# A change to a kernel

A Trainium2 kernel in raw Bass. Each change is traced through the code before it is run; then its result is given, and at the end why.

## The kernel

This version passes the check below. Parts that the changes do not touch are left out, as marked.

~~~python
import math
from contextlib import ExitStack
import numpy as np
import concourse.bass as bass
from concourse import mybir
ALU = mybir.AluOpType
ACT = mybir.ActivationFunctionType
AX = mybir.AxisListType
F32 = mybir.dt.float32
F32R = mybir.dt.float32r
U32 = mybir.dt.uint32
P = 128
D = 256
L = 256
KD = D // P
NT = L // P
# ... lines 17 to 24 left out
class Item:
    def __init__(self, turn, slot, per=2):
        self.turn, self.slot, self.per = turn, slot, per
        self.par = slot % 2
    @property
    def half(self):
        return self.turn * (self.per // 2) + self.slot // 2
    def ago(self, n):
        return Item(self.turn + (self.slot - n) // self.per, (self.slot - n) % self.per, self.per)
    def known(self):
        return isinstance(self.turn, int)
    def value(self):
        return self.per * self.turn + self.slot
    def before(self, n):
        return self.known() and self.value() < n
    def count(self, per, done):
        return self.turn * (self.per * per) + (self.slot * per + done)
# ... lines 42 to 50 left out
def run_steps(eng, n, stages, spare=0, per=2, peel=PEEL):
    last = max(lag for _, lag in stages)
    turns = (n - spare - peel) // per
    after = peel + turns * per
# ... lines 55 to 66 left out
def wait_apart(dve, spare, *waits):
    for semaphore, value in waits:
        dve.wait_ge(semaphore, value)
    dve.memset(spare, 0.0)
def split3(eng, out, lhs, rhs, start, stop):
    (lh, ll), (rh, rl) = lhs, rhs
    eng.matmul(out, lh, rh, start=start, stop=False)
    eng.matmul(out, lh, rl, start=False, stop=False)
    return eng.matmul(out, ll, rh, start=False, stop=stop)
def mixer_phase(nc, n_seq, signals, following, xT, x, x1, w_in, w_out, norm_w, conv_w, conv_b, A_log, D_param, dt_bias, masks):
    H, N_STATE, D_CONV, DI = 8, 64, 4, 512
    HD = DI // H
    MI = DI // P
# ... lines 80 to 85 stand in the diff
        def sem(name):
            return signals.take("a_" + name)
        w_stage = sb("w_stage", [P, KD, W_IN])
        w_hi = sb("w_hi", [P, KD, C_DT], F32R)
        w_lo = sb("w_lo", [P, KD, C_DT], F32R)
        wo_stage = sb("wo_stage", [P, MI, D])
        wo_hi = sb("wo_hi", [P, MI, D], F32R)
        wo_lo = sb("wo_lo", [P, MI, D], F32R)
        nw = sb("nw", [P, MI])
        cw = sb("cw", [P, MI, D_CONV])
        cb = sb("cb", [P, MI])
        a_neg = sb("a_neg", [P, H])
        d_b = sb("d_b", [P, H])
        dtb = sb("dtb", [P, H])
        mk = sb("mk", [P, 3, P])
        upto, after, ident = mk[:, 0, :], mk[:, 1, :], mk[:, 2, :]
        spare = sb("spare", [P, 1])
        pow_half = sb("pow_half", [P, NT])
        rms_eps = sb("rms_eps", [P, NT])
        ln_eps = sb("ln_eps", [P, NT])
        xT_f = sb("xT_f", [P, 2, KD, L])
        xT_hi = sb("xT_hi", [P, 2, KD, L], F32R)
        xT_lo = sb("xT_lo", [P, 2, KD, L], F32R)
# ... lines 109 to 117 stand in the diff
        v_na = sb("v_na", [P, NT * H])
# ... lines 119 to 126 stand in the diff
        x_t = sb("x_t", [P, NT, DI])
        xd = sb("xd", [P, NT, DI])
        cx = sb("cx", [P, DI])
        rc = sb("rc", [P, 2 * H])
        t1 = sb("t1", [P, NT, DI])
        off_r = sb("off_r", [P, DI])
        t2 = sb("t2", [P, DI])
        y = sb("y", [P, 2, NT, DI])
        sq = sb("sq", [P, DI])
# ... lines 136 to 140 left out
        res = sb("res", [P, NT, D])
        st = sb("st", [P, NT, 6])
        mv = sb("mv", [P, NT, 2])
# ... lines 144 to 147 left out
        p23 = ctx.enter_context(nc.psum_tensor("a_p23", [P, 2, 512], F32))
        p45 = ctx.enter_context(nc.psum_tensor("a_p45", [P, 2, 512], F32))
        p6 = ctx.enter_context(nc.psum_tensor("a_p6", [P, 512], F32))
        p7 = ctx.enter_context(nc.psum_tensor("a_p7", [P, 512], F32))
        ps_xc = p01[:, :, :].rearrange("p b (m t) -> p (b m) t", m=2)
        ps_yT = p23[:, :, :].rearrange("p b (m t) -> p (b m) t", m=2)
        ps_bc = p6[:, 0:L]
        ps_out = p6[:, :].rearrange("p (c d) -> p c d", c=NT)
# ... lines 156 to 161 stand in the diff
        s_wout = sem("wout")
        s_whi_a = sem("whi_a")
        s_pow = sem("pow")
        s_xT_in = [sem("xT_in0"), sem("xT_in1")]
        s_x_in = [sem("x_in0"), sem("x_in1")]
# ... lines 167 to 180 stand in the diff
        def _(sp):
            sp.dma_start(w_stage[:, :, :], w_in.rearrange("(k p) n -> p k n", p=P)).then_inc(s_w_in, 16)
            sp.dma_start(xT_f[:, 0, :, :], xT[:, :, 0:L]).then_inc(s_xT_in[0], 16)
            sp.dma_start(wo_stage[:, :, :], w_out.rearrange("(k p) n -> p k n", p=P)).then_inc(s_load, 16)
            sp.dma_start(nw[:, :], norm_w).then_inc(s_load, 16)
            sp.dma_start(cw[:, :, :], conv_w).then_inc(s_load, 16)
            sp.dma_start(cb[:, :], conv_b).then_inc(s_load, 16)
            sp.dma_start(a_neg[:, :], A_log.partition_broadcast(P)).then_inc(s_load, 16)
# ... lines 189 to 194 stand in the diff
                    sp.wait_ge(s_xlo, b.ago(2).count(1, 1))
                    sp.wait_ge(s_small, b.ago(2).count(1, 1))
                sp.dma_start(xT_f[:, b.par, :, :], xT[:, :, bass.ds(b.value() * L, L)]).then_inc(s_xT_in[b.par], 16)
            def load_x(b):
                if not b.before(2):
                    sp.wait_ge(s_res, b.ago(2).count(NT, NT))
                sp.dma_start(x_f[:, b.par, :, :], x[bass.ds(b.value() * L, L), :].rearrange("(c p) d -> p c d", p=P)
                             ).then_inc(s_x_in[b.par], 16)
            def store(b):
                sp.wait_ge(s_x1, b.count(NT, NT))
                sp.dma_start(x1[bass.ds(b.value() * L, L), :].rearrange("(c p) d -> p c d", p=P), x1_t[:, b.par, :, :]
# ... lines 206 to 215 left out
        def _(pe):
            def pair(hi, lo, *at):
                return hi[at], lo[at]
            def in_x(b):
# ... lines 220 to 233 left out
            def in_z(b):
# ... lines 235 to 240 left out
                for c in range(NT):
                    for k in range(KD):
                        last = split3(pe, p45[:, c, :],
                                      pair(xT_hi, xT_lo, slice(None), b.par, k, slice(P * c, P * c + P)),
                                      pair(w_hi, w_lo, slice(None), k, slice(C_Z, C_Z + DI)), k == 0, k == KD - 1)
                last.then_inc(s_z, 1)
            def in_bc(b):
                if b.before(1):
                    pe.wait_ge(s_wprep, 3)
                if not b.before(3):
                    pe.wait_ge(s_res, b.ago(3).count(NT, NT))
                elif not b.before(1):
                    pe.wait_ge(s_bcc, b.ago(1).count(1, 1))
                for k in range(KD):
                    last = split3(pe, ps_bc, pair(w_hi, w_lo, slice(None), k, slice(C_BC, C_DT)),
# ... lines 256 to 293 stand in the diff
            def turn_x(b):
                pe.wait_ge(s_sx, b.count(1, 1))
                if b.known() and b.value() == n_seq - 1:
                    pe.wait_ge(s_xt, b.ago(1).count(1, 1))
                else:
                    pe.wait_ge(s_zs, b.ago(-1).count(1, 1))
                for c in range(NT):
                    for m in range(MI):
                        last = pe.transpose(p45[:, c, P * m:P * m + P], sx[:, b.par, m, P * c:P * c + P], ident)
                last.then_inc(s_T, 1)
# ... lines 304 to 319 left out
            def turn_y(b):
# ... lines 321 to 326 left out
            def out(b):
                if b.before(1):
                    pe.wait_ge(s_wout, MI + 2)
                pe.wait_ge(s_ylo, b.count(1, 1))
                if b.known() and b.value() >= n_seq - 2:
                    pe.wait_ge(s_res, b.ago(1).count(NT, NT))
                else:
                    pe.wait_ge(s_bcc, b.ago(-2).count(1, 1))
                for c in range(NT):
                    for m in range(MI):
                        last = split3(pe, ps_out[:, c, :], pair(yT_hi, yT_lo, slice(None), m, slice(P * c, P * c + P)),
# ... lines 338 to 352 stand in the diff
                    act.wait_ge(s_pow, 2)
                else:
                    act.wait_ge(s_conv, b.ago(1).count(12, 12))
                    act.wait_ge(s_sx, b.ago(1).count(1, 1))
                act.activation(xc_pad[:, :, D_CONV - 1:], ps_xc, ACT.Copy).then_inc(s_pad, 1)
                for m in range(MI):
                    last = act.activation(conv[:, m, :], ps_xc[:, m, :], ACT.Identity,
                                          bias=cb[:, m:m + 1], scale=cw[:, m, D_CONV - 1:D_CONV])
                last.then_inc(s_tap, 1)
            def squares(b):
                for c in range(NT):
                    act.wait_ge(s_y, b.count(NT, c + 1))
                    if c:
                        act.wait_ge(s_sq, b.count(NT, c))
                    elif not b.before(1):
                        act.wait_ge(s_sq, b.ago(1).count(NT, NT))
                    if not b.before(2) and c == 0:
# ... lines 370 to 380 stand in the diff
                    act.wait_ge(s_out, b.ago(1).count(1, 1))
                act.activation(yT_hi[:, :, :], ps_yT, ACT.Copy).then_inc(s_yhi, 1)
            def take_bc(b):
                act.wait_ge(s_bc, b.count(1, 1))
                if not b.before(2):
                    act.wait_ge(s_g, b.ago(2).count(1, 1))
                for w in range(2):
                    last = act.activation(bc[:, b.par, w, :], ps_bc[N_STATE * w:N_STATE * w + N_STATE, :], ACT.Copy)
                last.then_inc(s_bcc, 1)
            def exp_rc(b):
                act.wait_ge(s_g, b.count(1, 1))
# ... lines 392 to 396 left out
            def exp_decay(c):
                def run(b):
                    act.wait_ge(s_E, b.count(NT, c + 1))
                    if not b.before(1):
                        act.wait_ge(s_mt, b.ago(1).count(NT, c + 1))
                    act.activation(e_x[:, c, :, :].rearrange("p h t -> p (h t)"),
                                   p23[:, :, :].rearrange("p b t -> p (b t)"), ACT.Exp).then_inc(s_exp, 1)
                return run
            def take_x(b):
                act.wait_ge(s_T, b.count(1, 1))
                if not b.before(1):
                    act.wait_ge(s_Y, b.ago(1).count(NT, NT))
# ... lines 409 to 419 stand in the diff
                act.wait_ge(s_dex, b.count(1, 1))
                if not b.before(1):
# ... lines 422 to 434 stand in the diff
                    dve.tensor_scalar(wo_stage[:, m, :], wo_stage[:, m, :], nw[:, m:m + 1], DI ** 0.5,
                                      ALU.mult, ALU.mult).then_inc(s_wout, 1)
                dve.wait_ge(s_wout, MI)
                dve.tensor_copy(wo_hi[:, :, :], wo_stage[:, :, :]).then_inc(s_wout, 1)
# ... lines 439 to 449 stand in the diff
                        dve.wait_ge(s_tap, b.count(1, 1))
                    for k in range(first, end):
                        for m in range(MI):
                            if k:
                                dve.wait_ge(s_conv, b.count(12, 4 * (k - 1) + m + 1))
                            dve.scalar_tensor_tensor(out=conv[:, m, :], in0=xc_pad[:, m, k:k + L],
# ... lines 456 to 467 stand in the diff
            def bias_dt(b):
                dve.wait_ge(s_small, b.count(1, 1))
                if not b.before(1):
                    dve.wait_ge(s_g, b.ago(1).count(1, 1))
                    dve.wait_ge(s_sp, b.ago(1).count(1, 1))
                dve.tensor_tensor(v_dt[:, :].rearrange("p (c h) -> p c h", c=NT),
                                  ps_dt.rearrange("p (c h) -> p c h", c=NT),
                                  dtb[:, :].unsqueeze(1).to_broadcast([P, NT, H]), ALU.add).then_inc(s_v, 1)
                dve.wait_ge(s_v, b.count(1, 1))
                if not b.before(1):
                    dve.wait_ge(s_dex, b.ago(1).count(1, 1))
                dve.scalar_tensor_tensor(out=v_na[:, :], in0=v_dt[:, :], scalar=-1.0, in1=v_dt[:, :],
                                         op0=ALU.mult, op1=ALU.min).then_inc(s_na, 1)
            def mask_g(b):
                dve.wait_ge(s_g, b.count(1, 1))
                if not b.before(1):
                    dve.wait_ge(s_off, b.ago(1).count(1, 1))
                dve.tensor_copy(g_m[:, 1, :], ps_g[:, 1, :])
                dve.tensor_tensor(g_m[:, 0:3:2, :], ps_g[:, 0:3:2, :], upto.unsqueeze(1).to_broadcast([P, 2, P]),
                                  ALU.mult).then_inc(s_gm, 1)
            def weigh(c):
                def run(b):
                    dve.wait_ge(s_exp, b.count(NT, c + 1))
# ... lines 491 to 517 stand in the diff
                dve.wait_ge(s_x_in[b.par], b.half * 16 + 16)
                if not b.before(1):
                    dve.wait_ge(s_x1, b.ago(1).count(NT, NT))
                for c in range(NT):
                    dve.scalar_tensor_tensor(out=res[:, c, :], in0=ps_out[:, c, :], scalar=rinv[:, b.par, c:c + 1],
                                             in1=x_f[:, b.par, c, :], op0=ALU.mult, op1=ALU.add).then_inc(s_res, 1)
                for c in range(NT):
                    dve.wait_ge(s_res, b.count(NT, c + 1))
                    dve.bn_stats(st[:, c, :], res[:, c, :]).then_inc(s_st, 1)
# ... lines 527 to 537 left out
            def add_d(b):
                dve.wait_ge(s_xd, b.count(1, 1))
                for c in range(NT):
                    dve.wait_ge(s_Y, b.count(NT, c + 1))
                    if not b.before(1):
                        dve.wait_ge(s_y, b.ago(1).count(NT, NT))
                    dve.tensor_tensor(t1[:, c, :], p01[:, c, :], xd[:, c, :], ALU.add).then_inc(s_t1, 1)
                dve.wait_ge(s_off, b.count(1, 1))
                dve.wait_ge(s_rc, b.count(1, 1))
                if not b.before(1):
                    dve.wait_ge(s_t2, b.ago(1).count(1, 1))
# ... lines 549 to 572 stand in the diff
                pool.wait_ge(s_xhi, b.count(1, 1))
                if not b.before(2):
                    pool.wait_ge(s_bc, b.ago(2).count(1, 1))
                pool.tensor_tensor(xT_lo[:, b.par, :, :], xT_f[:, b.par, :, :], xT_hi[:, b.par, :, :].bitcast(F32),
                                   ALU.subtract).then_inc(s_xlo, 1)
            def scale_x(b):
                pool.wait_ge(s_xt, b.count(1, 1))
                pool.wait_ge(s_rc, b.count(1, 1))
                if not b.before(1):
                    pool.wait_ge(s_off, b.ago(1).count(1, 1))
                pool.tensor_tensor(cx[:, :].rearrange("p (h d) -> p h d", h=H),
                                   x_t[:, 0, :].rearrange("p (h d) -> p h d", h=H),
                                   rc[:, H:2 * H].unsqueeze(2).to_broadcast([P, H, HD]), ALU.mult).then_inc(s_cx, 1)
                if not b.before(1):
                    pool.wait_ge(s_t1, b.ago(1).count(NT, NT))
                for c in range(NT):
                    last = pool.tensor_tensor(xd[:, c, :].rearrange("p (h d) -> p h d", h=H),
# ... lines 590 to 604 stand in the diff
                    pool.wait_ge(s_yT, b.ago(2).count(1, 1))
                    pool.wait_ge(s_sq, b.ago(2).count(NT, NT))
                pool.wait_ge(s_zs, b.count(1, 1))
                pool.tensor_tensor(y[:, b.par, 0, :], t1[:, 0, :], zs[:, b.par, 0, :], ALU.mult).then_inc(s_y, 1)
                pool.wait_ge(s_or, b.count(1, 1))
                if not b.before(1):
                    pool.wait_ge(s_y, b.ago(1).count(NT, NT))
                pool.tensor_tensor(t2[:, :], t1[:, 1, :], off_r[:, :], ALU.add).then_inc(s_t2, 1)
                pool.wait_ge(s_t2, b.count(1, 1))
                pool.tensor_tensor(y[:, b.par, 1, :], t2[:, :], zs[:, b.par, 1, :], ALU.mult).then_inc(s_y, 1)
            def inv_rms(b):
# ... lines 616 to 623 left out
            def inv_std(b):
                pool.wait_ge(s_mv, b.count(NT, NT))
                if not b.before(1):
                    pool.wait_ge(s_rs, b.ago(1).count(1, 1))
                pool.tensor_tensor(ve[:, :], mv[:, :, 1], ln_eps[:, :], ALU.add).then_inc(s_ve, 1)
                pool.wait_ge(s_ve, b.count(1, 1))
                if not b.before(1):
                    pool.wait_ge(s_x1, b.ago(1).count(NT, NT))
                pool.tensor_tensor(rstd[:, :], ve[:, :], pow_half[:, 0:NT], ALU.pow).then_inc(s_rs, 1)
            pool.wait_ge(s_load, 16 * N_LOADS)
            pool.wait_ge(s_pow, 4)
            x_low(Item(0, 0))
            def x_low_next(b):
# ... lines 637 to 643 stand in the diff
        self.item, self.v, self.par = item, v, v % 2
    def ago(self, n):
        back = -((self.v - n) // self.PER)
        return Unit(self.item.ago(back), (self.v - n) % self.PER)
    def before(self, n):
        return self.item.known() and self.item.value() * self.PER + self.v < n
    def count(self, per, done):
        return self.item.count(self.PER * per, self.v * per + done)
def by_unit(stages, ahead, after):
# ... lines 653 to 662 left out
class Routing:
    def __init__(self, nc, ctx, n_seq, gate_w, w_parts, slots, lanes):
        def sb(name, shape, dt=F32):
            return ctx.enter_context(nc.sbuf_tensor("r_" + name, shape, dt))
# ... lines 667 to 670 left out
        rows = E * self.region + (E - 1) * L
# ... lines 672 to 679 left out
class AttentionWeights:
# ... lines 681 to 683 left out
    def __init__(self, nc, ctx, signals, wq, bq, wk, bk, wv, bv, wo, bo, masks):
        def sb(name, shape):
            return ctx.enter_context(nc.sbuf_tensor("b_" + name, shape, F32))
# ... lines 687 to 696 left out
        self.rows = self.w_stage[:, 0:2, :].rearrange("p i n -> p (i n)").rearrange("p (e r d) -> p e r d", e=E, r=2)
    def load(self, sp):
        wq, bq, wk, bk, wv, bv, wo, bo, masks = self.sources
# ... lines 700 to 708 left out
class Projections:
    LK, HD, DH = 77, 64, 1024
    MH = DH // P
    def __init__(self, nc, ctx):
        def sb(name, shape, dt=F32):
            return ctx.enter_context(nc.sbuf_tensor("b_" + name, shape, dt))
# ... lines 715 to 720 left out
def keys_values_phase(nc, n_seq, signals, done_with, ctxT, weights, proj, w2, routing, keys, values):
    LK, HD, DH, MH = proj.LK, proj.HD, proj.DH, proj.MH
# ... lines 723 to 728 left out
    with ExitStack() as ctx:
        def sb(name, shape, dt=F32):
            return ctx.enter_context(nc.sbuf_tensor("k_" + name, shape, dt))
        def sem(name):
            return signals.take("k_" + name)
# ... lines 734 to 750 left out
        s_k, s_v, s_kc, s_vc, s_chi, s_clo, s_khi, s_klo, s_vhi, s_vlo, s_ohi, s_ready = (
# ... lines 752 to 875 left out
def attention_phase(nc, n_seq, signals, x1, keys, values, x2, weights, proj, w2, rows_in, routing):
    LK, HD, DH, MH = proj.LK, proj.HD, proj.DH, proj.MH
# ... lines 878 to 881 left out
    with ExitStack() as ctx:
        def sb(name, shape, dt=F32):
            return ctx.enter_context(nc.sbuf_tensor("b_" + name, shape, dt))
        def sem(name):
            return signals.take("b_" + name)
        wq_hi, wq_lo, wo_hi, wo_lo, bq_s, kz = proj.wq_hi, proj.wq_lo, proj.wo_hi, proj.wo_lo, proj.bq_s, proj.kz
        bo_b, ident = weights.bo_b, weights.mk[:, 2, :]
        spare = sb("spare", [P, 1])
# ... lines 890 to 893 left out
        xT_hi = sb("xT_hi", [P, 2, KD, L], F32R)
# ... lines 895 to 907 left out
        res = sb("res", [P, NT, D])
        st = sb("st", [P, NT, 6])
        mv = sb("mv", [P, NT, 2])
# ... lines 911 to 914 left out
        before = sb("before", [P, P], BF16)
# ... lines 916 to 963 left out
        s_x, s_q, s_s, s_pT, s_oT, s_out, s_x2T, s_g, s_rank = (
            sem(n) for n in ("x", "q", "s", "pT", "oT", "out", "x2T", "g", "rank"))
        s_xhi, s_qc, s_exp, s_pTc, s_ohi, s_x2c = (sem(n) for n in ("xhi", "qc", "exp", "pTc", "ohi", "x2c"))
        s_xlo, s_mx, s_sum, s_rec, s_pn, s_olo, s_res, s_st, s_mv, s_x2 = (
            sem(n) for n in ("xlo", "mx", "sum", "rec", "pn", "olo", "res", "st", "mv", "x2"))
        s_xrb, s_ve, s_rs = (sem(n) for n in ("xrb", "ve", "rs"))
# ... lines 970 to 987 left out
        def _(sp):
            def rows(a, b):
# ... lines 990 to 1000 left out
            def load_keys(b):
                if not b.before(2):
                    sp.wait_ge(s_s, b.ago(2).count(4, 4))
                for a in range(2):
                    half = slice(HD * a, HD * a + HD)
# ... lines 1006 to 1034 left out
            run_steps(sp, n_seq, [(load_keys, 0), (load_xa_ahead, 0), (load_values, 0), (load_later, 0), (load_part, 0), (store, 3),
                                  (store_part, 1)],
                      spare=2, peel=8)
# ... lines 1038 to 1047 left out
        def _(pe):
            def turn_x(b):
# ... lines 1050 to 1072 left out
            def scores(u):
# ... lines 1074 to 1132 left out
            def gate(b):
                if b.before(1):
                    pe.wait_ge(s_const, 16 * 3)
                pe.wait_ge(s_x2c, b.count(1, 1))
                for j in range(NT):
                    for k in range(KD):
                        last = pe.matmul(ps_g[:, E * j:E * j + E], x2T[:, j, k, :], gw[:, k, :],
                                         start=(k == 0), stop=(k == KD - 1))
                last.then_inc(s_g, 1)
# ... lines 1142 to 1155 left out
        def _(act):
            def x_high(b):
                act.wait_ge(s_x, b.count(1, 1))
                if not b.before(2):
                    act.wait_ge(s_q, b.ago(2).count(4, 4))
                act.activation(xT_hi[:, b.par, :, :].rearrange("p k t -> p (k t)"), ps_x[:, :], ACT.Copy
                               ).then_inc(s_xhi, 1)
# ... lines 1163 to 1200 left out
        def _(dve):
# ... lines 1202 to 1234 left out
            def residual(b):
# ... lines 1236 to 1376 left out
        def _(pool):
# ... lines 1378 to 1388 left out
            def inv_std(b):
# ... lines 1390 to 1456 left out
def experts_phase(nc, signals, done_with, routing, b1, weights, w2):
    LN_E = 1e-6
    T = L
    n_tiles = routing.n_tiles
    X = 4
    with ExitStack() as ctx:
        def sb(name, shape, dt=F32):
            return ctx.enter_context(nc.sbuf_tensor("c_" + name, shape, dt))
        def sem(name):
            return signals.take("c_" + name)
        ident, rows_b = weights.mk[:, 2, :], weights.rows
        w1 = sb("w1", [P, 2, MF, 2, D], F32R)
        b1_c = sb("b1_c", [P, 2, MF])
        spare = sb("spare", [P, 1])
        pow_half = sb("pow_half", [P, NT])
        xa = sb("xa", [P, X, NT, WIDE])
        xT_hi = sb("xT_hi", [P, 2, KD, T], F32R)
# ... lines 1474 to 1479 left out
        st = sb("st", [P, NT, 6])
        mv = sb("mv", [P, 2, NT, 2])
# ... lines 1482 to 1497 left out
        s_xhi, s_gelu, s_hhi, s_os = (sem(n) for n in ("xhi", "gelu", "hhi", "os"))
        s_xlo, s_hlo, s_y, s_st, s_mv, s_t = (sem(n) for n in ("xlo", "hlo", "y", "st", "mv", "t"))
        s_xb, s_ve, s_rs, s_rw, s_held, s_to, s_part, s_share, s_move = (
# ... lines 1501 to 1541 left out
        def _(pe):
            def turn_x(t):
# ... lines 1544 to 1582 left out
        def _(act):
            def x_high(t):
                act.wait_ge(s_x, t.count(1, 1))
                if not t.before(2):
                    act.wait_ge(s_h, t.ago(2).count(1, 1))
                act.activation(xT_hi[:, t.par, :, :].rearrange("p k t -> p (k t)"), ps_x[t.par][:, :], ACT.Copy
                               ).then_inc(s_xhi, 1)
            def x_high_next(t):
                if not (t.known() and t.value() + 1 >= n_tiles):
                    x_high(t.ago(-1))
# ... lines 1593 to 1608 left out
            def scale_out(t):
# ... lines 1610 to 1613 left out
                for c in range(NT):
                    last = act.activation(o_s[:, t.par, c, :], tt[:, t.par, c, :], ACT.Copy,
                                          scale=rw[:, t.par, c:c + 1])
# ... lines 1617 to 1620 left out
        def _(dve):
# ... lines 1622 to 1629 left out
            def x_low_next(t):
# ... lines 1631 to 1684 left out
        def _(pool):
# ... lines 1686 to 1694 left out
            def scale(t):
# ... lines 1696 to 1717 left out
def finish_phase(nc, n_seq, signals, routing, x2, rows, masks, out):
    LN_EPS = 1e-5
    with ExitStack() as ctx:
        def sb(name, shape, dt=F32):
            return ctx.enter_context(nc.sbuf_tensor("d_" + name, shape, dt))
        def sem(name):
            return signals.take("d_" + name)
        X = 4
        ident = sb("ident", [P, P])
# ... lines 1727 to 1734 left out
        spare = sb("spare", [P, 1])
        st = sb("st", [P, NT, 6])
        mv = sb("mv", [P, 2, NT, 2])
# ... lines 1738 to 1747 left out
        s_w, s_wT, s_b, s_y, s_st, s_mv, s_rs, s_nm, s_ot = (
# ... lines 1749 to 1841 left out
        def _(pool):
            pool.wait_ge(s_one, 2)
            def join(b):
# ... lines 1845 to 1849 left out
            def inv_std(b):
# ... lines 1851 to 1859 left out
def program(nc, n_seq, xT, x, ctxT, a_w_in, a_w_out, a_norm_w, a_conv_w, a_conv_b, a_A_log, a_D_param, a_dt_bias,
            b_wq, b_bq, b_wk, b_bk, b_wv, b_bv, b_wo, b_bo, c_gate_w, c_w, c_b1, c_rows, masks, slots, lanes, out):
    x1 = nc.dram_tensor("x1_scratch", [n_seq * L, D], F32).ap()
# ... lines 1863 to 1923 left out
~~~

## The check

Each version is built for the chip and then run in the instruction-level simulator with its race detector on. The run must end, and the outputs must be finite and agree with the reference within bounds. A version can fail by a data race, a semaphore race, a deadlock, NaN or inf, wrong values, a read of memory that it has not written, or a refusal by the build. The simulator fills memory that was never written with NaN and refuses most reads of bytes that still belong to an earlier tile. The race detector takes semaphore waits and drains, with what follows from them, as order. Queue order serves between TensorE's matmuls and transposes, except in the row-tile case below; on another engine it does not order a compute instruction's write after an earlier compute instruction's read, whatever the distance. It also counts as data races, when nothing orders them, two engines on one PSUM bank and 32-partition quadrant, reads included; two matmuls from different row tiles of one tiling mode into one bank and quadrant; and two Pool instructions in which different Q7 cores both read or both write the same 16 partitions, the cores being counted from each operand's start partition. A wait on an engine's compute instruction covers its earlier compute instructions. Most reads of SBUF or PSUM bytes last written under another tensor's name are refused, padding included.

## Change 1, to the kernel above

~~~diff
--- before.py
+++ after.py
@@ -80,6 +80,7 @@
     C_Z, C_X, C_BC, C_DT = 0, DI, 2 * DI, 2 * DI + 2 * N_STATE
     W_IN = C_DT + H
     RMS_EPS, LN_EPS = 1e-6, 1e-5
+    NEVER = -1e6
     with ExitStack() as ctx:
         def sb(name, shape, dt=F32):
             return ctx.enter_context(nc.sbuf_tensor("a_" + name, shape, dt))
@@ -109,9 +110,7 @@
         x_f = sb("x_f", [P, 2, NT, D])
         xc_pad = sb("xc_pad", [P, MI, L + D_CONV - 1])
         conv = sb("conv", [P, MI, L])
-        conv_t = sb("conv_t", [P, MI, L])
         sx = sb("sx", [P, 2, MI, L])
-        z_t = sb("z_t", [P, NT, DI])
         zs = sb("zs", [P, 2, NT, DI])
         bc = sb("bc", [N_STATE, 2, 2, L])
         v_dt = sb("v_dt", [P, NT * H])
@@ -119,8 +118,19 @@
         v_ex = sb("v_ex", [P, NT * H])
         v_ln = sb("v_ln", [P, NT * H])
         v_sp = sb("v_sp", [P, NT * H])
-        l_dt = sb("l_dt", [P, 2, NT * H])
-        lm = sb("lm", [P, NT, H, P])
+        a_rep = sb("a_rep", [P, NT * H])
+        l_dt = sb("l_dt", [P, 2, 4, NT * H])
+        cum_hi = sb("cum_hi", [4 * NT * H, P], F32R)
+        cum = sb("cum", [4 * NT * H, P], F32R)
+        to_t = sb("to_t", [P, H, P], F32R)
+        to_s = sb("to_s", [P, NT, P], F32R)
+        mk_pair = sb("mk_pair", [P, 2, 3, P])
+        of_head = sb("of_head", [4 * NT * H, H])
+        of_block = sb("of_block", [4 * NT * H, NT])
+        of_part = sb("of_part", [4 * NT * H, 2])
+        sign = sb("sign", [4 * NT * H, 1])
+        to_t_sel = sb("to_t_sel", [4 * NT * H, H])
+        to_s_sel = sb("to_s_sel", [4 * NT * H, NT])
         g_m = sb("g_m", [P, 3, P])
         e_x = sb("e_x", [P, NT, H, P])
         mt = sb("mt", [P, NT, H, P])
@@ -156,6 +166,7 @@
         ps_g = p7[:, 0:3 * P].rearrange("p (g t) -> p g t", g=3)
         ps_dt = p7[:, 3 * P:3 * P + NT * H]
         ps_rc = p7[:, 3 * P + NT * H:3 * P + NT * H + 2 * H]
+        ps_cum = p7[0:4 * NT * H, 0:P]
         s_load = sem("load")
         s_w_in = sem("w_in")
         s_wprep = sem("wprep")
@@ -167,14 +178,15 @@
         s_x1_out = [sem("x1_out0"), sem("x1_out1")]
         s_xc, s_z, s_yT, s_bc, s_small, s_g, s_E, s_T, s_out, s_Y, s_off = (
             sem(n) for n in ("xc", "z", "yT", "bc", "small", "g", "E", "T", "out", "Y", "off"))
-        s_pad, s_tap, s_sq, s_yhi, s_zt, s_bcc, s_rc, s_exp, s_xt, s_ct, s_dex, s_dln = (
-            sem(n) for n in ("pad", "tap", "sq", "yhi", "zt", "bcc", "rc", "exp", "xt", "ct", "dex", "dln"))
-        s_xhi, s_conv, s_ylo, s_zs, s_v, s_na, s_gm, s_mt, s_sx, s_sp, s_l, s_res, s_st, s_mv, s_x1, s_t1, s_or = (
-            sem(n) for n in ("xhi", "conv", "ylo", "zs", "v", "na", "gm", "mt", "sx", "sp", "l", "res", "st",
-                             "mv", "x1", "t1", "or"))
+        s_cum = sem("cum")
+        s_pad, s_tap, s_sq, s_yhi, s_zs, s_bcc, s_rc, s_exp, s_xt, s_sx, s_dex, s_dln, s_xhi, s_chi = (
+            sem(n) for n in ("pad", "tap", "sq", "yhi", "zs", "bcc", "rc", "exp", "xt", "sx", "dex", "dln", "xhi", "chi"))
+        s_conv, s_ylo, s_v, s_na, s_gm, s_mt, s_sp, s_l, s_res, s_st, s_mv, s_x1, s_t1, s_or, s_sel, s_wn, s_to_s = (
+            sem(n) for n in ("conv", "ylo", "v", "na", "gm", "mt", "sp", "l", "res", "st", "mv", "x1", "t1", "or",
+                             "sel", "wn", "to_s"))
         s_xlo, s_cx, s_xd, s_lm, s_t2, s_y, s_ri, s_ve, s_rs = (
             sem(n) for n in ("xlo", "cx", "xd", "lm", "t2", "y", "ri", "ve", "rs"))
-        N_LOADS = 8
+        N_LOADS = 9
         W_PARTS = (slice(C_X, C_X + DI), slice(C_Z, C_Z + DI), slice(C_BC, C_DT))
         block = ctx.enter_context(nc.Block())
         @block.sync
@@ -189,6 +201,7 @@
             sp.dma_start(d_b[:, :], D_param.partition_broadcast(P)).then_inc(s_load, 16)
             sp.dma_start(dtb[:, :], dt_bias.partition_broadcast(P)).then_inc(s_load, 16)
             sp.dma_start(mk[:, :, :], masks).then_inc(s_load, 16)
+            sp.dma_start(mk_pair[P // 2:P, :, :, :], masks.rearrange("(k w) m t -> k w m t", w=2)).then_inc(s_load, 16)
             def load_xT(b):
                 if not b.before(2):
                     sp.wait_ge(s_xhi, b.ago(2).count(1, 1))
@@ -256,38 +269,41 @@
                                   pair(xT_hi, xT_lo, slice(None), b.par, k), k == 0, k == KD - 1)
                 last.then_inc(s_bc, 1)
             def step_size(b):
-                if not b.before(2):
-                    pe.wait_ge(s_or, b.ago(2).count(1, 1))
-                elif b.value() == 1:
-                    pe.wait_ge(s_v, 1)
+                if not b.before(1):
+                    pe.wait_ge(s_wn, b.ago(1).count(1, 1))
                 for c in range(NT):
                     for k in range(KD):
                         last = pe.matmul(ps_dt[:, H * c:H * c + H], xT_f[:, b.par, k, P * c:P * c + P],
                                          w_stage[:, k, C_DT:W_IN], start=(k == 0), stop=(k == KD - 1))
                 last.then_inc(s_small, 1)
             def scores(b):
-                if b.before(1):
-                    pe.wait_ge(s_load, 16 * N_LOADS)
-                if b.known() and b.value() == n_seq - 1:
-                    pe.wait_ge(s_or, b.ago(1).count(1, 1))
+                pe.wait_ge(s_wn, b.count(1, 1))
                 pe.wait_ge(s_bcc, b.count(1, 1))
-                pe.wait_ge(s_l, b.count(1, 1))
                 bT, cT = bc[:, b.par, 0, :], bc[:, b.par, 1, :]
                 pe.matmul(ps_g[:, 0:2, :].rearrange("p g t -> p (g t)"), bT[:, 0:P], cT, start=True, stop=True)
                 pe.matmul(ps_g[:, 2, :], bT[:, P:L], cT[:, P:L], start=True, stop=True)
-                pe.matmul(ps_rc[:, 0:H], upto, l_dt[:, b.par, H:2 * H], start=True, stop=True)
-                pe.matmul(ps_rc[:, H:2 * H], after, l_dt[:, b.par, 0:H], start=True, stop=True).then_inc(s_g, 1)
+                pe.matmul(ps_rc[:, 0:H], upto, l_dt[:, b.par, 0, H:2 * H], start=True, stop=True)
+                pe.matmul(ps_rc[:, H:2 * H], after, l_dt[:, b.par, 0, 0:H], start=True, stop=True).then_inc(s_g, 1)
+            def cumulate(b):
+                if b.before(1):
+                    pe.wait_ge(s_load, 16 * N_LOADS)
+                pe.wait_ge(s_l, b.count(1, 1))
+                if not b.before(1):
+                    pe.wait_ge(s_or, b.ago(1).count(1, 1))
+                pe.matmul(ps_cum, l_dt[:, b.par, :, :].rearrange("p r n -> p (r n)"), upto, start=True, stop=True
+                          ).then_inc(s_cum, 1)
             def decay(c):
                 def run(b):
                     if c == 0:
                         pe.wait_ge(s_lm, b.count(1, 1))
+                        pe.wait_ge(s_to_s, b.count(1, 1))
                         if not b.before(1):
                             pe.wait_ge(s_ylo, b.ago(1).count(1, 1))
                     else:
                         pe.wait_ge(s_exp, b.count(NT, 1))
                     for j in range(2):
-                        last = pe.matmul(p23[:, j, :], after,
-                                         lm[:, c, 4 * j:4 * j + 4, :].rearrange("p h t -> p (h t)"),
+                        last = pe.matmul(p23[:, j, :], to_s[:, c, :],
+                                         to_t[:, 4 * j:4 * j + 4, :].rearrange("p h t -> p (h t)"),
                                          start=True, stop=True)
                     last.then_inc(s_E, 1)
                 return run
@@ -338,15 +354,20 @@
                                       pair(wo_hi, wo_lo, slice(None), m), m == 0, m == MI - 1)
                 last.then_inc(s_out, 1)
             run_steps(pe, n_seq, [
-                (in_x, 0), (turn_y, 2), (in_z, 0), (in_bc, 0), (step_size, 0), (scores, 1), (decay(0), 1), (turn_x, 1),
+                (in_x, 0), (turn_y, 2), (cumulate, 1), (in_z, 0), (in_bc, 0), (step_size, 0), (scores, 1), (decay(0), 1), (turn_x, 1),
                 (decay(1), 1), (out, 2), (mix, 1), (mix_off, 1)])
         @block.scalar
         def _(act):
+            act.wait_ge(s_xT_in[0], 16)
+            act.activation(xT_hi[:, 0, :, :], xT_f[:, 0, :, :], ACT.Copy).then_inc(s_xhi, 1)
             act.wait_ge(s_w_in, 16)
             for part in W_PARTS:
                 act.activation(w_hi[:, :, part], w_stage[:, :, part], ACT.Copy).then_inc(s_whi_a, 1)
             act.wait_ge(s_load, 16 * N_LOADS)
             act.activation(a_neg[:, :], a_neg[:, :], ACT.Exp).then_inc(s_whi_a, 1)
+            def x_high_next(b):
+                if not (b.known() and b.value() + 1 >= n_seq):
+                    x_high(b.ago(-1))
             def take_xc(b):
                 act.wait_ge(s_xc, b.count(1, 1))
                 if b.before(1):
@@ -370,11 +391,11 @@
                         act.wait_ge(s_ri, b.ago(2).count(2, 1))
                     act.activation(sq[:, :], y[:, b.par, c, :], ACT.Square, accum_out=ss[:, b.par, c:c + 1]
                                    ).then_inc(s_sq, 1)
-            def tanh_z(b):
+            def silu_z(b):
                 act.wait_ge(s_z, b.count(1, 1))
-                if not b.before(1):
-                    act.wait_ge(s_zs, b.ago(1).count(1, 1))
-                act.activation(z_t[:, :, :], p45[:, :, :], ACT.Tanh, scale=0.5).then_inc(s_zt, 1)
+                if not b.before(2):
+                    act.wait_ge(s_y, b.ago(2).count(NT, NT))
+                act.activation(zs[:, b.par, :, :], p45[:, :, :], ACT.Silu).then_inc(s_zs, 1)
             def y_high(b):
                 act.wait_ge(s_yT, b.count(1, 1))
                 if not b.before(1):
@@ -409,11 +430,21 @@
                     act.wait_ge(s_xd, b.ago(1).count(1, 1))
                     act.wait_ge(s_cx, b.ago(1).count(1, 1))
                 act.activation(x_t[:, :, :], p45[:, :, :], ACT.Copy).then_inc(s_xt, 1)
-            def tanh_conv(b):
+            def silu_conv(b):
                 act.wait_ge(s_conv, b.count(12, 12))
-                if not b.before(1):
-                    act.wait_ge(s_sx, b.ago(1).count(1, 1))
-                act.activation(conv_t[:, :, :], conv[:, :, :], ACT.Tanh, scale=0.5).then_inc(s_ct, 1)
+                if not b.before(2):
+                    act.wait_ge(s_T, b.ago(2).count(1, 1))
+                act.activation(sx[:, b.par, :, :], conv[:, :, :], ACT.Silu).then_inc(s_sx, 1)
+            def x_high(b):
+                act.wait_ge(s_xT_in[b.par], b.half * 16 + 16)
+                if not b.before(2):
+                    act.wait_ge(s_bc, b.ago(2).count(1, 1))
+                act.activation(xT_hi[:, b.par, :, :], xT_f[:, b.par, :, :], ACT.Copy).then_inc(s_xhi, 1)
+            def cum_high(b):
+                act.wait_ge(s_cum, b.count(1, 1))
+                if not b.before(1):
+                    act.wait_ge(s_wn, b.ago(1).count(1, 1))
+                act.activation(cum_hi[:, :], ps_cum, ACT.Copy).then_inc(s_chi, 1)
             def softplus(b):
                 act.wait_ge(s_na, b.count(1, 1))
                 act.activation(v_ex[:, :], v_na[:, :], ACT.Exp).then_inc(s_dex, 1)
@@ -422,13 +453,13 @@
                     act.wait_ge(s_sp, b.ago(1).count(1, 1))
                 act.activation(v_ln[:, :], v_ex[:, :], ACT.Ln, bias=1.0).then_inc(s_dln, 1)
             run_steps(act, n_seq, [
-                (take_xc, 0), (squares, 2), (y_high, 2), (tanh_z, 0), (take_bc, 0), (exp_decay(0), 1), (exp_rc, 1),
-                (take_x, 1), (exp_decay(1), 1), (tanh_conv, 0), (softplus, 0)])
+                (take_xc, 0), (y_high, 2), (cum_high, 1), (silu_z, 0), (x_high_next, 0), (take_bc, 0), (squares, 2), (exp_decay(0), 1), (exp_rc, 1),
+                (take_x, 1), (exp_decay(1), 1), (silu_conv, 0), (softplus, 0)])
         @block.vector
         def _(dve):
             dve.memset(xc_pad[:, :, :], 0.0).then_inc(s_pow, 1)
             dve.memset(pow_half[:, :], -0.5).then_inc(s_pow, 1)
-            dve.memset(rms_eps[:, :], 16 * DI * RMS_EPS).then_inc(s_pow, 1)
+            dve.memset(rms_eps[:, :], DI * RMS_EPS).then_inc(s_pow, 1)
             dve.memset(ln_eps[:, :], LN_EPS).then_inc(s_pow, 1)
             def prep_out():
                 for m in range(MI):
@@ -439,11 +470,6 @@
                 dve.wait_ge(s_wout, MI + 1)
                 dve.tensor_tensor(wo_lo[:, :, :], wo_stage[:, :, :], wo_hi[:, :, :].bitcast(F32), ALU.subtract
                                   ).then_inc(s_wout, 1)
-            def x_high(b):
-                dve.wait_ge(s_xT_in[b.par], b.half * 16 + 16)
-                if not b.before(2):
-                    dve.wait_ge(s_bc, b.ago(2).count(1, 1))
-                dve.tensor_copy(xT_hi[:, b.par, :, :], xT_f[:, b.par, :, :]).then_inc(s_xhi, 1)
             def taps(first, end):
                 def run(b):
                     if first == 0:
@@ -456,12 +482,6 @@
                                                      scalar=cw[:, m, k:k + 1], in1=conv[:, m, :],
                                                      op0=ALU.mult, op1=ALU.add).then_inc(s_conv, 1)
                 return run
-            def gate(b):
-                dve.wait_ge(s_zt, b.count(1, 1))
-                if not b.before(2):
-                    dve.wait_ge(s_y, b.ago(2).count(NT, NT))
-                dve.scalar_tensor_tensor(out=zs[:, b.par, :, :], in0=z_t[:, :, :], scalar=1.0, in1=p45[:, :, :],
-                                         op0=ALU.add, op1=ALU.mult).then_inc(s_zs, 1)
             def y_low(b):
                 dve.wait_ge(s_yhi, b.count(1, 1))
                 dve.tensor_tensor(yT_lo[:, :, :], ps_yT, yT_hi[:, :, :].bitcast(F32), ALU.subtract).then_inc(s_ylo, 1)
@@ -491,27 +511,37 @@
                     dve.wait_ge(s_gm, b.count(1, 1))
                     if not b.before(1):
                         dve.wait_ge(s_Y, b.ago(1).count(NT, c + 1))
-                    dve.tensor_tensor(mt[:, c, :, :], e_x[:, c, :, :],
-                                      g_m[:, 2 * c, :].unsqueeze(1).to_broadcast([P, H, P]), ALU.mult
-                                      ).then_inc(s_mt, 1)
+                    dve.scalar_tensor_tensor(out=mt[:, c, :, :], in0=e_x[:, c, :, :], scalar=1.0,
+                                             in1=g_m[:, 2 * c, :].unsqueeze(1).to_broadcast([P, H, P]),
+                                             op0=ALU.min, op1=ALU.mult).then_inc(s_mt, 1)
                 return run
-            def silu_conv(b):
-                dve.wait_ge(s_ct, b.count(1, 1))
-                if not b.before(2):
-                    dve.wait_ge(s_T, b.ago(2).count(1, 1))
-                dve.scalar_tensor_tensor(out=sx[:, b.par, :, :], in0=conv_t[:, :, :], scalar=1.0, in1=conv[:, :, :],
-                                         op0=ALU.add, op1=ALU.mult).then_inc(s_sx, 1)
             def log_decay(b):
                 dve.wait_ge(s_dln, b.count(1, 1))
                 dve.scalar_tensor_tensor(out=v_sp[:, :], in0=v_dt[:, :], scalar=0.0, in1=v_ln[:, :],
                                          op0=ALU.max, op1=ALU.add).then_inc(s_sp, 1)
                 dve.wait_ge(s_sp, b.count(1, 1))
                 if not b.before(2):
-                    dve.wait_ge(s_lm, b.ago(2).count(1, 1))
                     dve.wait_ge(s_g, b.ago(2).count(1, 1))
-                dve.tensor_tensor(l_dt[:, b.par, :].rearrange("p (c h) -> p c h", c=NT),
-                                  v_sp[:, :].rearrange("p (c h) -> p c h", c=NT),
-                                  a_neg[:, :].unsqueeze(1).to_broadcast([P, NT, H]), ALU.mult).then_inc(s_l, 1)
+                dve.tensor_tensor(l_dt[:, b.par, :, :], v_sp[:, :].unsqueeze(1).to_broadcast([P, 4, NT * H]),
+                                  a_rep[:, :].unsqueeze(1).to_broadcast([P, 4, NT * H]), ALU.mult).then_inc(s_l, 1)
+            def cum_parts(b):
+                dve.wait_ge(s_chi, b.count(1, 1))
+                if b.before(1):
+                    dve.wait_ge(s_sel, 3)
+                else:
+                    dve.wait_ge(s_lm, b.ago(1).count(1, 1))
+                    dve.wait_ge(s_to_s, b.ago(1).count(1, 1))
+                dve.scalar_tensor_tensor(out=cum[:, :], in0=ps_cum, scalar=of_part[:, 1:2],
+                                         in1=cum_hi[:, :].bitcast(F32), op0=ALU.mult, op1=ALU.subtract
+                                         ).then_inc(s_wn, 1)
+                dve.wait_ge(s_wn, b.count(1, 1))
+                if b.before(1):
+                    dve.wait_ge(s_sel, 10)
+                else:
+                    dve.wait_ge(s_E, b.ago(1).count(NT, NT))
+                dve.tensor_tensor(to_s[32:64, :, :], cum[32:64, :].bitcast(F32).unsqueeze(1).to_broadcast([32, NT, P]),
+                                  to_s_sel[32:64, :].unsqueeze(2).to_broadcast([32, NT, P]), ALU.mult
+                                  ).then_inc(s_to_s, 1)
             def residual(b):
                 dve.wait_ge(s_out, b.count(1, 1))
                 dve.wait_ge(s_ri, b.count(2, 2))
@@ -549,24 +579,47 @@
                 dve.tensor_tensor(off_r[:, :].rearrange("p (h d) -> p h d", h=H),
                                   p7[:, :].rearrange("p (h d) -> p h d", h=H),
                                   rc[:, 0:H].unsqueeze(2).to_broadcast([P, H, HD]), ALU.mult).then_inc(s_or, 1)
-            x_high(Item(0, 0))
             for i, part in enumerate(W_PARTS):
                 dve.wait_ge(s_whi_a, i + 1)
                 dve.tensor_tensor(w_lo[:, :, part], w_stage[:, :, part], w_hi[:, :, part].bitcast(F32), ALU.subtract
                                   ).then_inc(s_wprep, 1)
-            def x_high_next(b):
-                if not (b.known() and b.value() + 1 >= n_seq):
-                    x_high(b.ago(-1))
+            def prep_decay():
+                rows = ident[0:4 * NT * H, 0:4 * NT * H]
+                dve.tensor_reduce(of_head[:, :], rows.rearrange("p (j h) -> p h j", h=H), AX.X, ALU.add
+                                  ).then_inc(s_sel, 1)
+                dve.tensor_reduce(of_block[:, :], rows.rearrange("p (g c h) -> p c g h", c=NT, h=H), AX.XY, ALU.add
+                                  ).then_inc(s_sel, 1)
+                dve.tensor_reduce(of_part[:, :], rows.rearrange("p (u w f) -> p w u f", u=2, w=2), AX.XY, ALU.add
+                                  ).then_inc(s_sel, 1)
+                dve.wait_ge(s_sel, 3)
+                dve.tensor_scalar(sign[:, :], of_part[:, 1:2], 2.0, -1.0, ALU.mult, ALU.add).then_inc(s_sel, 1)
+                dve.tensor_copy(to_s[0:32, :, :], of_block[0:32, :].unsqueeze(2).to_broadcast([32, NT, P])
+                                ).then_inc(s_sel, 1)
+                dve.tensor_copy(to_t[32:64, :, :], of_head[32:64, :].unsqueeze(2).to_broadcast([32, H, P])
+                                ).then_inc(s_sel, 1)
+                half = slice(P // 2, P)
+                dve.tensor_tensor(to_s[half, :, :], mk_pair[half, 0, 2, :].unsqueeze(1).to_broadcast([P // 2, NT, P]),
+                                  mk_pair[half, 1, 2, :].unsqueeze(1).to_broadcast([P // 2, NT, P]), ALU.add
+                                  ).then_inc(s_sel, 1)
+                dve.tensor_scalar(to_t[half, :, :], mk_pair[half, 0, 1, :].unsqueeze(1).to_broadcast([P // 2, H, P]),
+                                  NEVER, None, ALU.mult).then_inc(s_sel, 1)
+                dve.wait_ge(s_sel, 8)
+                dve.tensor_scalar(to_t_sel[:, :], of_head[:, :], sign[:, 0:1], None, ALU.mult).then_inc(s_sel, 1)
+                dve.tensor_scalar(to_s_sel[:, :], of_block[:, :], sign[:, 0:1], -1.0, ALU.mult, ALU.mult
+                                  ).then_inc(s_sel, 1)
             def prep_once(b):
                 if b.before(1):
                     dve.wait_ge(s_load, 16 * N_LOADS)
                     dve.wait_ge(s_whi_a, len(W_PARTS) + 1)
-                    dve.tensor_scalar(a_neg[:, :], a_neg[:, :], -1.0, None, ALU.mult).then_inc(s_wprep, 1)
+                    dve.tensor_scalar(a_rep[:, :].rearrange("p (c h) -> p c h", c=NT),
+                                      a_neg[:, :].unsqueeze(1).to_broadcast([P, NT, H]), -1.0, None, ALU.mult
+                                      ).then_inc(s_wprep, 1)
+                    prep_decay()
                     prep_out()
             run_steps(dve, n_seq, [
-                (prep_once, 0), (x_high_next, 0), (taps(0, 1), 0), (y_low, 2), (gate, 0), (bias_dt, 0), (mask_g, 1),
+                (prep_once, 0), (taps(0, 1), 0), (cum_parts, 1), (y_low, 2), (bias_dt, 0), (mask_g, 1),
                 (taps(1, 2), 0), (weigh(0), 1), (weigh(1), 1), (taps(2, 3), 0), (normalise, 3), (add_d, 1),
-                (silu_conv, 0), (log_decay, 0), (residual, 2)], spare=2)
+                (log_decay, 0), (residual, 2)], spare=2)
         @block.gpsimd
         def _(pool):
             def x_low(b):
@@ -590,15 +643,19 @@
                                               x_t[:, c, :].rearrange("p (h d) -> p h d", h=H),
                                               d_b[:, :].unsqueeze(2).to_broadcast([P, H, HD]), ALU.mult)
                 last.then_inc(s_xd, 1)
-            def spread_l(b):
-                pool.wait_ge(s_l, b.count(1, 1))
-                if not b.before(1):
+            def spread_cum(b):
+                pool.wait_ge(s_wn, b.count(1, 1))
+                if b.before(1):
+                    pool.wait_ge(s_sel, 10)
+                else:
                     pool.wait_ge(s_E, b.ago(1).count(NT, NT))
-                for c in range(NT):
-                    last = pool.tensor_tensor(lm[:, c, :, :],
-                                              l_dt[:, b.par, H * c:H * c + H].unsqueeze(2).to_broadcast([P, H, P]),
-                                              upto.unsqueeze(1).to_broadcast([P, H, P]), ALU.mult)
-                last.then_inc(s_lm, 1)
+                if b.known() and b.value() >= n_seq - 2:
+                    pool.wait_ge(s_rs, b.ago(2).count(1, 1))
+                else:
+                    pool.wait_ge(s_xlo, b.ago(-2).count(1, 1))
+                pool.tensor_tensor(to_t[0:32, :, :], cum[0:32, :].bitcast(F32).unsqueeze(1).to_broadcast([32, H, P]),
+                                   to_t_sel[0:32, :].unsqueeze(2).to_broadcast([32, H, P]), ALU.mult).then_inc(s_lm, 1)
+                pool.wait_ge(s_lm, b.count(1, 1))
             def join(b):
                 pool.wait_ge(s_t1, b.count(NT, 1))
                 if not b.before(2):
@@ -637,7 +694,7 @@
                 if not (b.known() and b.value() + 1 >= n_seq):
                     x_low(b.ago(-1))
             run_steps(pool, n_seq, [
-                (x_low_next, 0), (inv_rms, 2), (scale_x, 1), (join, 1), (spread_l, 0), (inv_std, 2)], spare=2)
+                (x_low_next, 0), (spread_cum, 1), (inv_rms, 2), (scale_x, 1), (join, 1), (inv_std, 2)], spare=2)
 class Unit:
     PER = 4
     def __init__(self, item, v):
~~~

### Trace

1. Hunks in order.
 - `NEVER` is added. `conv_t`, `z_t` and `lm` go. `a_rep`, a four-copy `l_dt`, `cum_hi`, `cum`, `to_t`, `to_s`, `mk_pair` and the selectors come.
 - `ps_cum` is laid over `p7[0:64, 0:128]`.
 - Semaphores: `s_zt`, `s_ct` go; `s_cum`, `s_chi`, `s_sel`, `s_wn`, `s_to_s` come. `N_LOADS` becomes 9, with one more DMA.
 - PE: `step_size` and `scores` wait on `s_wn`; `cumulate` is new; `decay` multiplies `to_s` by `to_t`.
 - ACT: takes over `x_high`/`x_high_next`, gains `cum_high`, `silu_z`, `silu_conv`; its stage list is reordered.
 - DVE: loses `x_high`, `gate`, `silu_conv`; gains `cum_parts`, `prep_decay`; `rms_eps` loses its 16.
 - Pool: `spread_cum` replaces `spread_l`.

2. Loads. On `s_load`: `wo_stage`, `nw`, `cw`, `cb`, `a_neg`, `d_b`, `dtb`, `mk` and `mk_pair`, nine, which matches `N_LOADS = 9`. Only `mk_pair[64:128]` is written, and `prep_decay` reads only `half = slice(64, 128)`.

3. Is the decay algebra right? Row index is 32u+16w+8c+h. `cum = ps_cum*of_part[:,1:2] - cum_hi` gives -hi for w=0 and lo for w=1; `sign` is -1 and +1. So `to_t` rows 0:32 hold hi and lo of cum(t) at head h, against `to_s` = block indicator. Rows 32:64 give -cum(s) against the head indicator. Rows 64:128 pair s=2k,2k+1 with -1e6 where 2k>t. The one pair not masked, s=2k+1 with t=2k, is capped by `op0=ALU.min` with 1.0 and then zeroed by the `upto` factor in `g_m`. The sums agree with cum(t)-cum(s).

4. Is every partition of `to_t` and `to_s` written? `to_s`: 0:32 copy, 32:64 `cum_parts`, 64:128 add. `to_t`: 0:32 Pool, 32:64 copy, 64:128 scalar. `decay(0)` waits `s_lm` and `s_to_s`; both producers passed `s_sel` 10 for item 0. All are covered. The DVE operands sharing an instruction start in one quadrant (32 with 32, 64 with 64).

5. Scale. Silu replaces twice Silu in both `sx` and `zs`, so y shrinks by 4 and its square by 16; `DI * RMS_EPS` follows. Consistent. The Trainium skill's ScalarE page names Silu among the functions.

6. Bank of `p7`. `cumulate(b)` waits `s_l(b)` (so `bias_dt(b)` has read) and `s_or(b-1)`. ACT reads after `s_cum`, DVE after `s_chi`. `step_size(b+1)` and `scores(b)` wait `s_wn(b)`. `bias_dt(b+1)` waits `s_g(b)`, after `scores(b)`. No overlap is found in the printed lines; `exp_rc`'s further waits are left out.

7. Reuse of buffers. `cum_hi`: `s_wn(b-1)`. `cum`: `s_lm(b-1)`, `s_to_s(b-1)`. `to_s`, `to_t`: `s_E(b-1)` to NT. `l_dt`: `s_g(b-2)`, which covers the earlier `cumulate(b-2)` on PE. `v_sp` rewritten in b: `s_dln(b)` leads back through `s_na(b)`, `s_g(b-1)`, `s_wn(b-1)`, `s_cum(b-1)` to `s_l(b-1)`. `zs`: `s_y(b-2)`. `sx`: `s_T(b-2)`. `conv`: the next `take_xc` waits `s_sx(b-1)`. `xT_hi`: `s_bc(b-2)`. All closed.

8. Does the turn order cycle? Turn 1: PE `in_x(1)`, `cumulate(0)` needs `s_l(0)` from turn 0. ACT `take_xc(1)`, `cum_high(0)`, `silu_z(1)`, then `x_high(2)`. DVE `taps(0,1)(1)`, `cum_parts(0)`. Pool `x_low(2)` then `spread_cum(0)`, whose `s_xlo` wait for item 2 is met by the instruction before it. No cycle in a middle turn.

9. Last trips: does `spread_cum` ask for an item that does not exist? Its list has `spare=2`, so the last items are known there: b=n-3 waits `s_xlo` of n-1, which exists; b=n-2 and n-1 use `s_rs` of n-4 and n-3. Closed.

10. Last trips of `x_high_next` on ACT. The guard is `if not (b.known() and b.value() + 1 >= n_seq): x_high(b.ago(-1))`. It skips only when `known()` holds, that is, when `turn` is a Python int. In a looped trip `turn` is symbolic, and the guard always calls `x_high(b+1)`. Which items are looped? `turns = (n - spare - peel) // per`, `after = peel + turns * per`.
 The list that held `x_high_next` before, on DVE, ends in `spare=2`, as does Pool's with `x_low_next`. The ACT list ends `(silu_conv, 0), (softplus, 0)])` with no `spare`, so spare is 0.

11. Numbers. `value()` is `per*turn + slot` and `par` is `slot % 2`, which points to an even peel. Taking peel 4 and n_seq 16 as an example: ACT has turns (16-0-4)//2 = 6 and after = 16, so items 14 and 15 are in the loop; with spare 2, turns 5 and after 14, so item 15 would be known. On ACT, looped item 15 therefore runs `x_high` of item 16: `act.wait_ge(s_xT_in[0], half*16+16)` with half 8, value 144. Items 0,2,...,14 are eight loads, and `s_xT_in[0]` ends at 128. No item 16 of `xT` exists to load.

12. Could other ACT stages hide it? The other lag-0 ACT stages ask only for items up to b. In the printed lines PE's spare-0 list uses its end tests in `turn_x` (lag 1) and `out` (lag 2), whose last items fall after the loop and are known; lag 0 has no such protection. Once ACT stops there, `take_bc`, `squares` and `exp_decay` behind it never run, and PE, DVE and Pool stop on `s_bcc`, `s_exp` and `s_sq`. The values of `PEEL` and `n_seq` and the rest of `run_steps` are left out; with an odd difference, or n_seq no larger than the peel, the last item would be known and the guard would hold.

13. Forecast. Algebra, buffer reuse and bank sharing close. The one fault is the look-ahead stage moved to a list without the spare trips, which makes ACT wait for a 17th-style load that never comes. For an even n_seq beyond the peel this is certain on every schedule, and a hang is forecast.

Verdict before the run: it deadlocks (chance of passing: 22 in 100).

### Result

The version deadlocked.

~~~text
DeadlockException: Deadlock detected!
simulate(): machine quiescent with 9 timeline(s) still parked — deadlock:
  The program has branches, so an instruction said to be still to come may never run.
  Core 0: ACT is stuck at I-1378 (EventSemaphore, just before kernel.py:442): a_xT_in0 (Sem110) is 256 and must be >= 272. Everything found on this core that adds to it has run; SP I-135 (DMACopy, kernel.py:210) is the last in program order.
  Core 0: PL is stuck at I-2510 (EventSemaphore, just before kernel.py:676): a_sq (Sem130) is 58 and must be >= 60. ACT I-1316 (Activation, kernel.py:392) adds 1 on each pass of its loop, and ACT is stuck in that loop at I-1378; 7 more instructions would add to it.
  Core 0: SP is stuck at I-189 (DMACopy, kernel.py:218): a_x1 (Sem153) is 56 and must be >= 58. DVE I-2136 (TensorScalarPtr, kernel.py:566) would add 1, but comes 9 instructions after I-2120, where DVE is stuck; 7 more instructions would add to it.
  Core 0: PE is stuck at I-899 (Matmult, kernel.py:305): a_exp (Sem135) is 60 and must be >= 61. ACT I-1324 (Activation, kernel.py:423) adds 1 on each pass of its loop, and ACT is stuck in that loop at I-1378; 5 more instructions would add to it.
  Core 0: DVE is stuck at I-2120 (EventSemaphore, just before kernel.py:514): a_exp (Sem135) is 60 and must be >= 61. ACT I-1324 (Activation, kernel.py:423) adds 1 on each pass of its loop, and ACT is stuck in that loop at I-1378; 5 more instructions would add to it.
~~~

## Trying a fix

Steps 10 and 11 found it. Here `a_xT_in0` ends at 256, sixteen even loads, and 272 is `16 * 16 + 16`, item 32 of 32. The ACT list needs `spare=2`, as DVE and Pool have, so that item 31 is known; the waits on `a_exp`, `a_sq` and `a_x1` only follow.

~~~diff
--- before.py
+++ after.py
@@ -455,5 +455,5 @@
             run_steps(act, n_seq, [
                 (take_xc, 0), (y_high, 2), (cum_high, 1), (silu_z, 0), (x_high_next, 0), (take_bc, 0), (squares, 2), (exp_decay(0), 1), (exp_rc, 1),
-                (take_x, 1), (exp_decay(1), 1), (silu_conv, 0), (softplus, 0)])
+                (take_x, 1), (exp_decay(1), 1), (silu_conv, 0), (softplus, 0)], spare=2)
         @block.vector
         def _(dve):
~~~

With `spare=2` the last two items leave the ACT loop, so `value() + 1 >= n_seq` is decided for item 31 and no `x_high` of item 32 is issued. All earlier waits keep their counts and order. The new risk is small: more unrolled ACT code. A race or wrong values that the deadlock hid could still show, since only the deadlock was reported; the printed reuse waits close, so a pass is likely. Chance of passing: 82 in 100.

The patched version passed the check.

The run confirms that `spare=2` on the ACT list ends the deadlock; the patched version was not run on a chip. The patch cures the fault: the `x_high` past the end is no longer issued, no wait is added and no part of the change is given up. The phrase "item 32 of 32" is loose: the wait for 272 is indeed the one for item 32, but the 32 items are 0 to 31, so item 32 does not exist. That item 31 becomes known rests partly on left-out lines of `run_steps`.

## Why change 1 failed

The rule comes from the code: a look-ahead guarded by `known()` needs its last items outside the loop, because a looped item has a `turn` that is not an int. Before the change `x_high_next` stood in the DVE list, whose `spare=2` protected it. A chip would hang too, since no instruction supplies the increment; the Trainium skill's page on debugging hangs names unsatisfiable semaphore waits as a cause.

The trace in hindsight. The forecast was right. Steps 10 and 11 decided it: the `known()` guard in a list without `spare`. The worked example for 16 items has the same form as the run's case of 32.

Step 12 is loose in "PE, DVE and Pool stop on `s_bcc`, `s_exp` and `s_sq`": the message shows PE and DVE both on `a_exp` and Pool on `a_sq`, and none of the engines it lists on `a_bcc`.

`PEEL`, `n_seq` and the rest of `run_steps` are left out, so steps 11 to 13 rested on assumed values. The result settles that the last item was in the loop. The patched version keeps the decay algebra and buffer reuse of steps 3 to 9, so the check found no fault in them.

To carry over. When a look-ahead stage guarded by `known()` moves to another engine's stage list, check that the new list keeps the last items out of the loop as the old one did, and work out the wait value for the item past the end.
